# A change to a kernel

A Trainium2 kernel in Tile for eight cores. Each change is traced through the code before it is run; then its result is given, and at the end why.

## The inputs

From the reference program:

~~~python
kernel_name = 'mk_decoder_postln_d1_seqx_r8_f606eb'
~~~

The reference program's inputs, by name, type and shape, before any split over the cores:

~~~text
x: bfloat16 [1, 1024, 128]
ctx_1024: bfloat16 [1, 6404, 128]
L0_attn_qkv_w: bfloat16 [128, 384]
L0_attn_qkv_b: bfloat16 [384]
L0_attn_proj_w: bfloat16 [128, 128]
L0_attn_proj_b: bfloat16 [128]
L0_ffn_gate_w: bfloat16 [8, 128]
L0_ffn_w13_weight: bfloat16 [8, 512, 128]
L0_ffn_w2_weight: bfloat16 [8, 128, 256]
~~~

## The kernel

This version passes the check below.

~~~python
from contextlib import ExitStack
import concourse.bass as bass
from concourse import mybir
from concourse.masks import make_identity
F32 = mybir.dt.float32
F32R = mybir.dt.float32r
F16 = mybir.dt.float16
BF16 = mybir.dt.bfloat16
AF = mybir.ActivationFunctionType
ALU = mybir.AluOpType
AX = mybir.AxisListType
ET = mybir.EngineType
PSUM = bass.MemoryType.PSUM
N = 1024
F = 6404
FM = 6400
NCH = 51
E = 8
SCALE = 8.0 ** -0.5
BETA = 0.89
def input_shard_spec():
    return {}
def kernel(tc, ins, outs):
    nc = tc.nc
    x, ctx = ins["x"], ins["ctx_1024"]
    out = outs[0]
    with (
        tc.tile_pool(name="const", bufs=1) as cp,
        tc.tile_pool(name="work", bufs=1) as wp,
        tc.tile_pool(name="pp", bufs=3) as pp,
        tc.tile_pool(name="gp", bufs=5) as gp,
        tc.tile_pool(name="po", bufs=2, space=PSUM) as po,
        tc.tile_pool(name="pm", bufs=2, space=PSUM) as pm,
        tc.manual_schedule(engines={ET.PE, ET.Activation, ET.DVE, ET.Pool}),
        ExitStack() as es,
    ):
        ps_cm = tc.tile_pool(name="ps", bufs=2, space=PSUM)
        ps = ps_cm.__enter__()
        def mtile(shape, dt=F32, name="m"):
            return pm.tile(shape, dt, name=name, tag="m")
        pid = nc.vector.partition_id()
        xT = cp.tile([128, 1, N], BF16, name="xT")
        nc.sync.dma_start_transpose(out=xT[:], in_=x[0])
        wqkv = cp.tile([128, 384], BF16, name="wqkv")
        nc.scalar.dma_start(out=wqkv[:], in_=ins["L0_attn_qkv_w"][:, :])
        bq = cp.tile([1, 384], BF16, name="bq")
        nc.scalar.dma_start(out=bq[:], in_=ins["L0_attn_qkv_b"][:].unsqueeze(0))
        wpj = cp.tile([128, 128], BF16, name="wpj")
        bp = cp.tile([1, 128], BF16, name="bp")
        bvc = cp.tile([128, 1], BF16, name="bvc")
        gw = cp.tile([128, 8], BF16, name="gw")
        ctxT = cp.tile([128, 1, NCH * 128], BF16, name="ctxT")
        ctxb = cp.tile([128, NCH, 128], BF16, name="ctxb")
        w13T = cp.tile([128, 1, E * 512], BF16, name="w13T")
        w2T = cp.tile([128, 2, E * 128], BF16, name="w2T")
        nc.sync.dma_start_transpose(out=ctxT[:, :, 0:FM], in_=ctx[0, 0:FM])
        nc.sync.dma_start(out=wpj[:], in_=ins["L0_attn_proj_w"][:, :])
        nc.sync.dma_start(out=bp[:], in_=ins["L0_attn_proj_b"][:].unsqueeze(0))
        nc.sync.dma_start(out=bvc[:], in_=ins["L0_attn_qkv_b"][256:384].unsqueeze(1))
        for k in range(5):
            nc.sync.dma_start(
                out=ctxb[:, 10 * k:10 * k + 10, :],
                in_=ctx[0, 1280 * k:1280 * (k + 1)].rearrange("(c p) h -> p c h", p=128),
            )
        idf = cp.tile([128, 128], F32, name="idf")
        make_identity(nc, idf[:])
        tiny = cp.tile([1, 2], F32, name="tiny")
        nc.vector.memset(tiny[:], 0.0)
        warm = cp.tile([128, 256], BF16, name="warm")
        nc.vector.memset(warm[:], 0.0)
        v3 = wp.tile([128, 8, 16, 32], BF16, name="v3")
        nc.gpsimd.memset(v3[:, :, :, 16:32], 1.0)
        nc.scalar.activation(tiny[:, 0:1], tiny[:, 1:2], AF.Exp)
        wt = ps.tile([128, 2, 512], F32, name="wt", tag="s")
        for k in range(13):
            nc.tensor.matmul(wt[:, 0, 0:256], lhsT=warm[:, 0:128], rhs=warm[:, 0:256], start=True, stop=True)
        dirs = cp.tile([128, 2, 8], F32, name="dirs")
        dtmp = [dirs[:, 0], cp.tile([128, 8], F32, name="dt0")[:], cp.tile([128, 8], F32, name="dt1")[:], dirs[:, 1]]
        nc.vector.tensor_reduce(out=dirs[:, 0], in_=idf[:].rearrange("p (g d) -> p d g", d=8), axis=AX.X, op=ALU.add)
        g16 = cp.tile([128, 16], F32, name="g16")
        nc.vector.tensor_reduce(out=g16[:], in_=idf[:].rearrange("p (g d) -> p g d", d=8), axis=AX.X, op=ALU.add)
        for b in range(3):
            a = dtmp[b].rearrange("p (x s y) -> p x s y", s=2, y=1 << b)
            r = dtmp[b + 1].rearrange("p (x s y) -> p x s y", s=2, y=1 << b)
            nc.gpsimd.tensor_add(r[:, :, 0], a[:, :, 0], a[:, :, 1])
            nc.gpsimd.tensor_sub(r[:, :, 1], a[:, :, 0], a[:, :, 1])
        nc.gpsimd.tensor_scalar(dirs[:, 1], dirs[:, 1], 8.0 ** -0.5, None, ALU.mult)
        hb = cp.tile([128, 2, 4, 16], F32, name="hb")
        g4 = g16[:].rearrange("p (t l i) -> p t l i", t=2, l=2)
        dflat = dirs[:].rearrange("p s m -> p (s m)")
        for t in range(2):
            nc.gpsimd.tensor_mul(hb[:, t], dflat.unsqueeze(1).to_broadcast([128, 4, 16]),
                                 g4[:, t, 0, :].unsqueeze(2).to_broadcast([128, 4, 16]))
        lmk = cp.tile([128, 1], F32, name="lmk")
        nc.vector.tensor_reduce(out=lmk[:], in_=g4[:, :, 1, :], axis=AX.XY, op=ALU.add)
        m4 = cp.tile([128, 4], F32, name="m4")
        nc.vector.tensor_reduce(out=m4[:], in_=g4.rearrange("p t l i -> p i t l"), axis=AX.XY, op=ALU.add)
        nml = cp.tile([128, 1], F32, name="nml")
        nc.vector.tensor_scalar_mul(nml[:], lmk[:], -1.0)
        m0 = cp.tile([128, 1], F32, name="m0")
        nc.vector.tensor_scalar(m0[:], lmk[:], -1.0, 1.0, ALU.mult, ALU.add)
        g8 = cp.tile([128, 8], F32, name="g8")
        nc.vector.tensor_reduce(out=g8[:], in_=idf[:].rearrange("p (g m) -> p g m", m=16), axis=AX.X, op=ALU.add)
        bc = cp.tile([128, 2, 2, 4, 8], BF16, name="bc")
        nc.vector.memset(bc[:], 0.0)
        nc.vector.tensor_scalar_mul(bc[:, :, 1, :, 0], g8[:].rearrange("p (t i) -> p t i", t=2), -BETA / 128.0)
        m4f = cp.tile([128, 4, 128], BF16, name="m4f")
        nc.vector.tensor_copy(m4f[:], m4[:].unsqueeze(2).to_broadcast([128, 4, 128]))
        ones = cp.tile([1, 128], BF16, name="ones")
        nc.vector.memset(ones[:], 1.0)
        wq0 = cp.tile([128, 4, 2, 32], BF16, name="wq0")
        nc.vector.memset(wq0[:, :, 1, :], 0.0)
        bq0 = cp.tile([1, 4, 2, 32], BF16, name="bq0")
        nc.vector.memset(bq0[:], 0.0)
        ni0 = cp.tile([128, 128], BF16, name="ni0")
        nc.vector.tensor_scalar(ni0[:], idf[:], m0[:], -1.0, ALU.mult, ALU.mult)
        wk2 = cp.tile([128, 4, 2, 32], BF16, name="wk2")
        wq2 = cp.tile([128, 4, 2, 32], BF16, name="wq2")
        bq2 = cp.tile([1, 4, 2, 32], BF16, name="bq2")
        wq_v = wqkv[:, 0:128].rearrange("p (a c) -> p a c", a=4)
        wk_v = wqkv[:, 128:256].rearrange("p (a c) -> p a c", a=4)
        bq_v = bq[:, 0:128].rearrange("p (a c) -> p a c", a=4)
        for l in range(2):
            nc.vector.tensor_copy(wk2[:, :, l, :], wk_v)
            nc.vector.tensor_copy(wq2[:, :, l, :], wq_v)
            nc.scalar.copy(bq2[:, :, l, :], bq_v)
        nc.scalar.copy(bq0[:, :, 0, :], bq_v)
        def fl(t):
            return t[:].rearrange("p (u t) l c -> p u (t l c)", u=2)
        wk2f, wq2f, wq0f, bq2f, bq0f = fl(wk2), fl(wq2), fl(wq0), fl(bq2), fl(bq0)
        xo = cp.tile([128, 128], BF16, name="xo")
        nc.vector.tensor_copy(xo[:], xT[:, 0, :].rearrange("p (t r) -> p t r", r=8)[:, :, bass.ds(pid, 1)].rearrange("p t r -> p (t r)"))
        nc.vector.tensor_copy(wq0[:, :, 0, :], wq_v)
        onef = cp.tile([128, 128], F32, name="onef")
        mhalf = cp.tile([128, 1], F32, name="mhalf")
        idb = cp.tile([128, 128], BF16, name="idb")
        def late_constants():
            nc.gpsimd.memset(ctxb[:, 50, :], 0.0)
            nc.gpsimd.memset(ctxT[:, 0, FM:], 0.0)
            nc.gpsimd.memset(mhalf[:], -0.5)
            nc.gpsimd.memset(onef[:], 1.0)
            nc.gpsimd.tensor_copy(idb[:], idf[:])
            nc.sync.dma_start(out=ctxb[0:4, 50, :], in_=ctx[0, FM:F])
            with nc.allow_non_contiguous_dma(reason="four columns"):
                nc.sync.dma_start(out=ctxT[:, 0, FM:F], in_=ctx[0, FM:F].rearrange("a b -> b a"))
                nc.sync.dma_start(out=gw[:], in_=ins["L0_ffn_gate_w"][:, :].rearrange("e h -> h e"))
            nc.sync.dma_start_transpose(out=w13T[:], in_=ins["L0_ffn_w13_weight"].rearrange("e i h -> (e i) h"))
            nc.sync.dma_start_transpose(out=w2T[:], in_=ins["L0_ffn_w2_weight"].rearrange("e h i -> (e h) i"))
        kk = wp.tile([128, 2, N], BF16, name="kk")
        kk2 = wp.tile([128, 2, N], BF16, name="kk2")
        qq1 = wp.tile([128, 2, 4, 128], BF16, name="qq1")
        qq2 = wp.tile([128, 2, 4, 128], BF16, name="qq2")
        qh = [wp.tile([128, 128], BF16, name=f"qh{u}") for u in range(2)]
        aq = [wp.tile([128, 128], BF16, name=f"aq{u}") for u in range(2)]
        qz = [wp.tile([128, 128], BF16, name=f"qz{u}") for u in range(2)]
        wc = [wp.tile([128, 128], BF16, name=f"wc{u}") for u in range(2)]
        ma = [wp.tile([128, 1], F32, name=f"ma{u}") for u in range(2)]
        bcf = bc[:].rearrange("p t l i d -> p (t l i d)")
        hbf = hb[:].rearrange("p t i m -> p (t i m)")
        def kproj_mm(u, lo, hi):
            kp = mtile([128, hi - lo], name="kp")
            nc.tensor.matmul(kp[:], lhsT=wk2f[:, u, :], rhs=xT[:, 0, lo:hi], start=True, stop=True)
            return kp
        def khigh(kp, n, eng):
            kh = pp.tile([128, 512], BF16, name="kh")
            if eng is nc.scalar:
                nc.scalar.copy(kh[:, 0:n], kp[:])
            else:
                nc.vector.tensor_copy(kh[:, 0:n], kp[:])
            return kh
        def ksplit(u, lo, hi, kp, kh):
            n = hi - lo
            nc.vector.scalar_tensor_tensor(
                out=kk[:, u, lo:hi], in0=kh[:, 0:n], scalar=nml[:], in1=kp[:], op0=ALU.mult, op1=ALU.add)
            nc.gpsimd.tensor_scalar(kk2[:, u, lo:hi], kh[:, 0:n], m0[:], lmk[:], ALU.mult, ALU.add)
        def kproj(u, lo, hi):
            kp = kproj_mm(u, lo, hi)
            ksplit(u, lo, hi, kp, khigh(kp, hi - lo, nc.vector))
        def kscale(u, kp):
            nc.vector.tensor_reduce(out=ma[u][:], in_=kp[:], axis=AX.X, op=ALU.add, apply_absolute_value=True)
            nc.vector.tensor_scalar(wc[u][:], hbf, ma[u][:], None, ALU.mult)
        def vproj(b):
            vp = mtile([128, 4, 128], name="vp")
            for k in range(4):
                c = 4 * b + k
                nc.tensor.matmul(vp[:, k, :], lhsT=xT[:, 0, 128 * c:128 * (c + 1)], rhs=wqkv[:, 256:384], start=True, stop=True)
            vv = vp[:].rearrange("p c (h d) -> p c h d", d=8)
            sl = slice(4 * b, 4 * b + 4)
            nc.vector.tensor_copy(v3[:, sl, :, 0:8], vv)
            nc.vector.tensor_sub(v3[:, sl, :, 8:16], vv, v3[:, sl, :, 0:8])
        def qproj(u, pool):
            pq = pool.tile([128, 128], F32, name="pq", tag="o" if pool is po else "m")
            nc.tensor.matmul(pq[:], lhsT=wq2f[:, u, :], rhs=xo[:], start=True, stop=False)
            nc.tensor.matmul(pq[:], lhsT=bq2f[:, u, :], rhs=ones[:], start=False, stop=True)
            return pq
        def qsize(u, pool):
            hq = pool.tile([128, 128], F32, name="hq", tag="o" if pool is po else "m")
            nc.tensor.matmul(hq[:], lhsT=wc[u][:], rhs=qh[u][:], start=True, stop=True)
            nc.scalar.activation(aq[u][:], hq[:], AF.Abs)
        def zmat(u, pool):
            z = pool.tile([128, 128], F32, name="z", tag="o" if pool is po else "m")
            nc.tensor.matmul(z[:], lhsT=wq0f[:, u, :], rhs=xo[:], start=True, stop=False)
            nc.tensor.matmul(z[:], lhsT=bq0f[:, u, :], rhs=ones[:], start=False, stop=False)
            nc.tensor.matmul(z[:], lhsT=ni0[:], rhs=qh[u][:], start=False, stop=False)
            nc.tensor.matmul(z[:], lhsT=bcf, rhs=aq[u][:], start=False, stop=True)
            return z
        def expand(dst, src, u):
            nc.vector.tensor_mul(dst[:, u], src[u][:].unsqueeze(1).to_broadcast([128, 4, 128]), m4f[:])
        def S_half(s, u, c, w):
            a, b = ((kk, qq1), (kk2, qq2))[w]
            for t in range(2):
                nc.tensor.matmul(
                    s[:, t, :], lhsT=a[64 * t:64 * t + 64, u, 128 * c:128 * c + 128],
                    rhs=b[64 * t:64 * t + 64, u].rearrange("p i q -> p (i q)"),
                    start=(w == 0), stop=(w == 1))
        def S(u, c):
            s = ps.tile([128, 2, 512], F32, name="s", tag="s")
            S_half(s, u, c, 0)
            S_half(s, u, c, 1)
            return s
        def EXP(s):
            p = pp.tile([128, 2, 512], F16, name="p")
            nc.scalar.activation(p[:], s[:], AF.Exp, scale=SCALE)
            return p
        ops = [None, None]
        def PV(u, c, p):
            if c == 0:
                ops[u] = po.tile([128, 2, 128], F32, name="op", tag="o")
            for t in range(2):
                for i in range(4):
                    nc.tensor.matmul(
                        ops[u][32 * i:32 * i + 32, t, :], lhsT=v3[:, c, 8 * u + 4 * t + i, :],
                        rhs=p[:, t, 128 * i:128 * i + 128],
                        start=(c == 0 and t == 0), stop=(c == 7 and t == 1), skip_group_check=True)
        o = wp.tile([128, 128], F32, name="o")
        def epilogue(u):
            raw = [pp.tile([128, 128], F32, name=f"raw{t}") for t in range(2)]
            tp = mtile([128, 8, 32], name="tp")
            for t in range(2):
                nc.vector.tensor_copy(raw[t][:], ops[u][:, t])
                nc.tensor.transpose(tp[:, 4 * t:4 * t + 4, :], raw[t][:], idf[:])
            if u == 1:
                warm_up(2)
            rd = wp.tile([128, 8], F32, name=f"rd{u}")
            nc.vector.reciprocal(rd[:], tp[:, :, 16])
            t1 = pp.tile([128, 8, 8], F32, name="t1")
            nc.vector.tensor_reduce(out=t1[:], in_=tp[:, :, 0:16].rearrange("p h (s d) -> p h d s", s=2), axis=AX.X, op=ALU.add)
            nc.vector.tensor_mul(o[:, 64 * u:64 * u + 64].rearrange("p (h d) -> p h d", d=8), t1[:],
                                 rd[:].unsqueeze(2).to_broadcast([128, 8, 8]))
        spool = [ps, 1024]
        def warm_up(n):
            wt = spool[0].tile([128, spool[1]], F32, name="wt", tag="s")
            for k in range(n):
                nc.tensor.matmul(wt[:, 0:256], lhsT=warm[:, 0:128], rhs=warm[:, 0:256], start=True, stop=True)
        kp0 = kproj_mm(0, 0, 128)
        pq0 = qproj(0, po)
        kscale(0, kp0)
        kh0 = khigh(kp0, 128, nc.scalar)
        nc.scalar.copy(qh[0][:], pq0[:])
        ksplit(0, 0, 128, kp0, kh0)
        late_constants()
        qsize(0, pm)
        z0 = zmat(0, po)
        expand(qq1, qh, 0)
        nc.scalar.copy(qz[0][:], z0[:])
        kp0 = kproj_mm(0, 128, 512)
        kh0 = khigh(kp0, 384, nc.scalar)
        s_of, p_of = {}, {}
        s_of[0] = ps.tile([128, 2, 512], F32, name="s", tag="s")
        S_half(s_of[0], 0, 0, 0)
        expand(qq2, qz, 0)
        S_half(s_of[0], 0, 0, 1)
        ksplit(0, 128, 512, kp0, kh0)
        vproj(0)
        s_of[1] = S(0, 1)
        def q1():
            pq1 = qproj(1, pm)
            nc.scalar.copy(qh[1][:], pq1[:])
        def k1a():
            kp = kproj_mm(1, 0, 128)
            kh = khigh(kp, 128, nc.vector)
            kscale(1, kp)
            ksplit(1, 0, 128, kp, kh)
        def k1b():
            qsize(1, pm)
        def k1c():
            z1 = zmat(1, pm)
            nc.vector.tensor_copy(qz[1][:], z1[:])
        cs = wp.tile([128, 8], F32, name="cs")
        cjk = wp.tile([128, 1408], BF16, name="cjk")
        def cmax(k):
            nc.vector.tensor_reduce(out=cs[:, k:k + 1], in_=ctxb[:, 10 * k:10 * k + 10, :].rearrange("p c h -> p (c h)"),
                                    axis=AX.X, op=ALU.max, apply_absolute_value=True)
        def csquare():
            nc.scalar.activation(cjk[:], ctxb[:, 40:NCH, :].rearrange("p c h -> p (c h)"), AF.Square, accum_out=cs[:, 4:5])
        def cbound():
            c4 = wp.tile([128, 4], F32, name="c4")
            nc.vector.tensor_mul(c4[:], cs[:, 0:4], cs[:, 0:4])
            nc.vector.tensor_reduce(out=cs[:, 5:6], in_=c4[:], axis=AX.X, op=ALU.max)
            nc.vector.scalar_tensor_tensor(out=cs[:, 6:7], in0=cs[:, 5:6], scalar=128.0, in1=cs[:, 4:5], op0=ALU.mult, op1=ALU.add)
        units = [(u, c) for u in range(2) for c in range(8)]
        side = {
            0: lambda: kproj(0, 512, 1024),
            1: lambda: q1(),
            2: lambda: vproj(1),
            3: lambda: k1a(),
            4: lambda: (k1b(), expand(qq1, qh, 1)),
            5: lambda: (k1c(), kproj(1, 128, 512)),
            6: lambda: (expand(qq2, qz, 1), kproj(1, 512, 1024)),
            8: lambda: cmax(0),
            9: lambda: epilogue(0),
            10: lambda: cmax(1),
            11: lambda: cmax(2),
            12: lambda: cmax(3),
        }
        for n in range(16):
            p_of[n] = EXP(s_of[n])
            if n + 1 >= 2 and n + 1 < 16:
                s_of[n + 1] = S(*units[n + 1])
            if n >= 1:
                PV(*units[n - 1], p_of[n - 1])
            if n in side:
                side[n]()
        bvb = wp.tile([128, 128], BF16, name="bvb")
        nc.gpsimd.tensor_copy(bvb[:], bvc[:].to_broadcast([128, 128]))
        gwf = wp.tile([128, 8], F32, name="gwf")
        nc.gpsimd.tensor_copy(gwf[:], gw[:])
        PV(*units[15], p_of[15])
        csquare()
        warm_up(2)
        epilogue(1)
        y = po.tile([128, 128], F32, name="y", tag="o")
        nc.tensor.matmul(y[:], lhsT=xo[:], rhs=idb[:], start=True, stop=False)
        nc.tensor.matmul(y[:], lhsT=bvb[:], rhs=wpj[:], start=False, stop=False)
        nc.tensor.matmul(y[:], lhsT=ones[:], rhs=bp[:], start=False, stop=False)
        warm_up(3)
        nc.scalar.activation(tiny[:, 0:1], tiny[:, 1:2], AF.Gelu_apprx_tanh)
        oT = mtile([128, 128], name="oT")
        nc.tensor.transpose(oT[:], o[:], idf[:])
        warm_up(3)
        oh = wp.tile([128, 128], BF16, name="oh")
        ol = wp.tile([128, 128], BF16, name="ol")
        cbound()
        nc.scalar.copy(oh[:], oT[:])
        nc.vector.tensor_sub(ol[:], oT[:], oh[:])
        nc.tensor.matmul(y[:], lhsT=oh[:], rhs=wpj[:], start=False, stop=False)
        nc.tensor.matmul(y[:], lhsT=ol[:], rhs=wpj[:], start=False, stop=True)
        ca = mtile([128, 1], name="ca")
        nc.tensor.matmul(ca[:], lhsT=onef[:], rhs=cs[:, 6:7], start=True, stop=True)
        warm_up(11)
        ps_cm.__exit__(None, None, None)
        px = es.enter_context(tc.tile_pool(name="px", bufs=4, space=PSUM))
        spool[:] = [px, 512]
        def layernorm(src, dst, between=None):
            st = pp.tile([128, 6], F32, name="st")
            nc.vector.bn_stats(st[:], src)
            mv = pp.tile([128, 2], F32, name="mv")
            nc.vector.bn_aggr(mv[:], st[:])
            ve = pp.tile([128, 1], F32, name="ve")
            nc.vector.tensor_scalar_add(ve[:], mv[:, 1:2], 1e-5)
            rs = pp.tile([128, 1], F32, name="rs")
            nc.gpsimd.tensor_tensor(rs[:], ve[:], mhalf[:], ALU.pow)
            xc = pp.tile([128, 128], F32, name="xc")
            nc.vector.tensor_scalar_sub(xc[:], src, mv[:, 0:1])
            if between is not None:
                between()
            nc.vector.tensor_scalar_mul(dst, xc[:], rs[:])
        al = wp.tile([128, 1], F32, name="al")
        ia = wp.tile([128, 1], F32, name="ia")
        def hscale():
            ci = wp.tile([128, 1], F32, name="ci")
            nc.vector.tensor_scalar_max(ci[:], ca[:], 1e-30)
            nc.vector.reciprocal(ci[:], ci[:])
            nc.vector.tensor_scalar(al[:], ci[:], 450.0, 1.0, ALU.mult, ALU.min)
            nc.vector.reciprocal(ia[:], al[:])
        x1 = wp.tile([128, 128], F32, name="x1")
        layernorm(y[:], x1[:])
        x1T = mtile([128, 128], name="x1T")
        nc.tensor.transpose(x1T[:], x1[:], idf[:])
        xh = wp.tile([128, 128], BF16, name="xh")
        xl = wp.tile([128, 128], BF16, name="xl")
        warm_up(2)
        nc.scalar.copy(xh[:], x1T[:])
        nc.vector.tensor_sub(xl[:], x1T[:], xh[:])
        hscale()
        acc = po.tile([128, 128], F32, name="acc", tag="o")
        nu = (NCH + 3) // 4
        def S2(k):
            n = min(4, NCH - 4 * k)
            s = px.tile([128, 4, 128], F32, name="s2", tag="s")
            order = ([(w, j) for w in range(2) for j in range(n)] if k == 0
                     else [(w, j) for j in range(n) for w in range(2)])
            for w, j in order:
                c = 4 * k + j
                nc.tensor.matmul(s[:, j, :], lhsT=ctxT[:, 0, 128 * c:128 * c + 128], rhs=(xh, xl)[w][:],
                                 start=(w == 0 and (j == 0 or k > 0)), stop=(w == 1), skip_group_check=(k == 0))
            return s
        def GH(k, s):
            n = min(4, NCH - 4 * k)
            g = gp.tile([128, 4, 128], F32, name="g")
            nc.scalar.activation(g[:, 0:n], s[:, 0:n], AF.Gelu_apprx_tanh)
            h = gp.tile([128, 4, 128], F16, name="h")
            nc.vector.scalar_tensor_tensor(out=h[:, 0:n], in0=s[:, 0:n], scalar=al[:], in1=g[:, 0:n],
                                           op0=ALU.mult, op1=ALU.mult)
            return h
        def AV(k, h):
            n = min(4, NCH - 4 * k)
            for j in range(n):
                c = 4 * k + j
                nc.tensor.matmul(acc[:], lhsT=h[:, j, :], rhs=ctxb[:, c, :], start=(c == 0), stop=(c == NCH - 1))
        hk = {}
        for k in range(nu + 3):
            if k < nu:
                hk[k] = GH(k, S2(k))
            if k >= 3:
                AV(k - 3, hk[k - 3])
        nc.scalar.activation(tiny[:, 0:1], tiny[:, 1:2], AF.Silu)
        y2 = wp.tile([128, 128], F32, name="y2")
        warm_up(14)
        nc.vector.scalar_tensor_tensor(out=y2[:], in0=acc[:], scalar=ia[:], in1=x1[:], op0=ALU.mult, op1=ALU.add)
        x2 = wp.tile([128, 128], F32, name="x2")
        layernorm(y2[:], x2[:])
        ev = wp.tile([128, 8, 128], BF16, name="ev")
        with tc.collective(replica_groups=[list(range(8))], shared_outs=[ev[:]], sems=1) as cc:
            (recv,) = cc.sems
            x2T = mtile([128, 128], name="x2T")
            nc.tensor.transpose(x2T[:], x2[:], idf[:])
            warm_up(2)
            x2b = wp.tile([128, 128], BF16, name="x2b")
            x2f = wp.tile([128, 128], F32, name="x2f")
            nc.scalar.copy(x2b[:], x2T[:])
            nc.vector.tensor_copy(x2f[:], x2T[:])
            gus, sis, acs, oes, tes = {}, {}, {}, {}, {}
            def GU(e):
                gus[e] = px.tile([128, 4, 128], F32, name="gu", tag="s")
                for j in range(4):
                    col = e * 512 + 128 * j
                    nc.tensor.matmul(gus[e][:, j, :], lhsT=w13T[:, 0, col:col + 128], rhs=x2b[:], start=True, stop=True)
            def SILU(e):
                sis[e] = gp.tile([128, 2, 128], F32, name="si")
                nc.scalar.activation(sis[e][:], gus[e][:, 0:2, :], AF.Silu)
            def MUL(e):
                acs[e] = gp.tile([128, 2, 128], BF16, name="ac")
                nc.vector.tensor_mul(acs[e][:], gus[e][:, 2:4, :], sis[e][:])
            def OE(e):
                if e % 2 == 0:
                    oe = po.tile([128, 2, 128], F32, name="oe", tag="o")
                    oes[e], oes[e + 1] = oe[:, 0], oe[:, 1]
                for j in range(2):
                    nc.tensor.matmul(oes[e], lhsT=acs[e][:, j, :], rhs=w2T[:, j, 128 * e:128 * e + 128],
                                     start=(j == 0), stop=(j == 1))
            def SCL(e):
                tes[e] = gp.tile([128, 128], BF16, name="te")
                nc.scalar.activation(tes[e][:], oes[e], AF.Copy, scale=cw[:, e:e + 1])
            def SUM(e):
                nc.tensor.matmul(ym[:], lhsT=idb[:], rhs=tes[e][:], start=(e == 0), stop=(e == 5))
            GU(0)
            lg = mtile([128, 8], name="lg")
            nc.tensor.matmul(lg[:], lhsT=x2f[:], rhs=gwf[:], start=True, stop=True)
            GU(1)
            GU(2)
            GU(3)
            ym = mtile([128, 128], name="ym")
            for e in range(4):
                SILU(e)
            lg3 = lg[:].rearrange("p (g e) -> p g e", e=2)
            lp = wp.tile([128, 4, 2], F32, name="lp")
            nc.vector.tensor_copy(lp[:], lg3)
            gm8 = wp.tile([128, 4, 2], F32, name="gm8")
            nc.vector.tensor_max(gm8[:], lp[:, :, 0:1].to_broadcast([128, 4, 2]), lp[:, :, 1:2].to_broadcast([128, 4, 2]))
            gt = wp.tile([128, 8], F32, name="gt")
            nc.vector.max(gt[:], gm8[:].rearrange("p g e -> p (g e)"))
            mk = wp.tile([128, 8], F32, name="mk")
            nc.vector.tensor_scalar(mk[:], gm8[:].rearrange("p g e -> p (g e)"), gt[:, 2:3], -1e30, ALU.is_lt, ALU.mult)
            lm = wp.tile([128, 8], F32, name="lm")
            nc.vector.tensor_add(lm[:], lp[:].rearrange("p g e -> p (g e)"), mk[:])
            MUL(0)
            t8 = wp.tile([128, 8], F32, name="t8")
            nc.vector.max(t8[:], lm[:])
            MUL(1)
            df = wp.tile([128, 1], F32, name="df")
            nc.vector.tensor_sub(df[:], t8[:, 0:1], t8[:, 1:2])
            th = wp.tile([128, 1], F32, name="th")
            nc.scalar.activation(th[:], df[:], AF.Tanh, scale=0.5)
            MUL(2)
            c2 = wp.tile([128, 8], F32, name="c2")
            nc.vector.tensor_scalar(c2[:], lm[:], t8[:, 1:2], None, ALU.is_ge)
            MUL(3)
            w2s = wp.tile([128, 1], F32, name="w2s")
            nc.vector.tensor_scalar(w2s[:], th[:], -0.5, 0.5, ALU.mult, ALU.add)
            c1 = wp.tile([128, 8], F32, name="c1")
            nc.vector.tensor_scalar(c1[:], lm[:], t8[:, 0:1], th[:], ALU.is_ge, ALU.mult)
            cw = wp.tile([128, 8], F32, name="cw")
            nc.vector.scalar_tensor_tensor(out=cw[:], in0=c2[:], scalar=w2s[:], in1=c1[:], op0=ALU.mult, op1=ALU.add)
            for e in range(4):
                GU(e + 4)
                OE(e)
                SILU(e + 4)
                MUL(e + 4)
            for e in range(4):
                SCL(e)
            SUM(0)
            SUM(1)
            OE(4)
            OE(5)
            SUM(2)
            SUM(3)
            OE(6)
            OE(7)
            for e in range(4, 6):
                SCL(e)
                SUM(e)
            ya = wp.tile([128, 128], F32, name="ya")
            nc.vector.tensor_add(ya[:], ym[:], x2[:])
            yb = wp.tile([128, 128], F32, name="yb")
            nc.vector.scalar_tensor_tensor(out=yb[:], in0=oes[6], scalar=cw[:, 6:7], in1=ya[:], op0=ALU.mult, op1=ALU.add)
            y3 = wp.tile([128, 128], F32, name="y3")
            nc.vector.scalar_tensor_tensor(out=y3[:], in0=oes[7], scalar=cw[:, 7:8], in1=yb[:], op0=ALU.mult, op1=ALU.add)
            x3 = wp.tile([128, 128], BF16, name="x3")
            layernorm(y3[:], x3[:])
            cc.remote_dma_broadcast_einops(ev[:], x3[:], remote_sem=recv, repeat="R p f -> S p R f")
            cc.wait_inc(recv, 16, acquire=[ev[:]])
        nc.sync.dma_start(out=out[0].rearrange("(p r) f -> p r f", r=8), in_=ev[:])
~~~

## The check

Each version is built for the chip and then run in the instruction-level simulator with its race detector on. The run must end, and the outputs must be finite and agree with the reference within bounds. A version can fail by a data race, a semaphore race, a deadlock, NaN or inf, wrong values, a read of memory that it has not written, or a refusal by the build. The simulator fills memory that was never written with NaN and refuses most reads of bytes that still belong to an earlier tile. Tile gives a tile its slot at its first write; tiles of one tag take their slots in the order in which the code first writes them, while other ready work may be reordered; a deadlock over slots is found when the kernel is built. The race detector takes semaphore waits and drains, with what follows from them, as order. Queue order serves between TensorE's matmuls and transposes, except in the row-tile case below; on another engine it does not order a compute instruction's write after an earlier compute instruction's read, whatever the distance. It also counts as data races, when nothing orders them, two engines on one PSUM bank and 32-partition quadrant, reads included; two matmuls from different row tiles of one tiling mode into one bank and quadrant; and two Pool instructions in which different Q7 cores both read or both write the same 16 partitions, the cores being counted from each operand's start partition. A wait on an engine's compute instruction covers its earlier compute instructions. Most reads of SBUF or PSUM bytes last written under another tensor's name are refused, padding included.

## Change 1, to the kernel above

~~~diff
--- before.py
+++ after.py
@@ -18,6 +18,8 @@
 E = 8
 SCALE = 8.0 ** -0.5
 BETA = 0.89
+DEN_LO = 1e3
+DEN_HI = 1e8
 def input_shard_spec():
     return {}
 def kernel(tc, ins, outs):
@@ -233,6 +235,7 @@
                         rhs=p[:, t, 128 * i:128 * i + 128],
                         start=(c == 0 and t == 0), stop=(c == 7 and t == 1), skip_group_check=True)
         o = wp.tile([128, 128], F32, name="o")
+        safe = wp.tile([128, 16], F32, name="safe")
         def epilogue(u):
             raw = [pp.tile([128, 128], F32, name=f"raw{t}") for t in range(2)]
             tp = mtile([128, 8, 32], name="tp")
@@ -243,10 +246,15 @@
                 warm_up(2)
             rd = wp.tile([128, 8], F32, name=f"rd{u}")
             nc.vector.reciprocal(rd[:], tp[:, :, 16])
+            dn = wp.tile([128, 8], F32, name=f"dn{u}")
+            nc.vector.tensor_copy(dn[:], tp[:, :, 16])
             t1 = pp.tile([128, 8, 8], F32, name="t1")
             nc.vector.tensor_reduce(out=t1[:], in_=tp[:, :, 0:16].rearrange("p h (s d) -> p h d s", s=2), axis=AX.X, op=ALU.add)
             nc.vector.tensor_mul(o[:, 64 * u:64 * u + 64].rearrange("p (h d) -> p h d", d=8), t1[:],
                                  rd[:].unsqueeze(2).to_broadcast([128, 8, 8]))
+            dc = wp.tile([128, 8], F32, name=f"dc{u}")
+            nc.vector.tensor_scalar(dc[:], dn[:], DEN_LO, DEN_HI, ALU.max, ALU.min)
+            nc.vector.tensor_tensor(safe[:, 8 * u:8 * u + 8], dc[:], dn[:], ALU.is_equal)
         spool = [ps, 1024]
         def warm_up(n):
             wt = spool[0].tile([128, spool[1]], F32, name="wt", tag="s")
@@ -347,6 +355,8 @@
         nc.tensor.matmul(y[:], lhsT=ol[:], rhs=wpj[:], start=False, stop=True)
         ca = mtile([128, 1], name="ca")
         nc.tensor.matmul(ca[:], lhsT=onef[:], rhs=cs[:, 6:7], start=True, stop=True)
+        nsafe = mtile([1, 16], name="nsafe")
+        nc.tensor.matmul(nsafe[:], lhsT=onef[:, 0:1], rhs=safe[:], start=True, stop=True)
         warm_up(11)
         ps_cm.__exit__(None, None, None)
         px = es.enter_context(tc.tile_pool(name="px", bufs=4, space=PSUM))
@@ -361,9 +371,9 @@
             rs = pp.tile([128, 1], F32, name="rs")
             nc.gpsimd.tensor_tensor(rs[:], ve[:], mhalf[:], ALU.pow)
             xc = pp.tile([128, 128], F32, name="xc")
-            nc.vector.tensor_scalar_sub(xc[:], src, mv[:, 0:1])
             if between is not None:
                 between()
+            nc.vector.tensor_scalar_sub(xc[:], src, mv[:, 0:1])
             nc.vector.tensor_scalar_mul(dst, xc[:], rs[:])
         al = wp.tile([128, 1], F32, name="al")
         ia = wp.tile([128, 1], F32, name="ia")
@@ -374,7 +384,54 @@
             nc.vector.tensor_scalar(al[:], ci[:], 450.0, 1.0, ALU.mult, ALU.min)
             nc.vector.reciprocal(ia[:], al[:])
         x1 = wp.tile([128, 128], F32, name="x1")
-        layernorm(y[:], x1[:])
+        nsum = wp.tile([1, 1], F32, name="nsum")
+        unsafe = wp.tile([1, 1], mybir.dt.int32, name="unsafe")
+        def count():
+            nc.vector.tensor_reduce(out=nsum[:], in_=nsafe[:], axis=AX.X, op=ALU.add)
+            nc.vector.tensor_scalar(unsafe[:], nsum[:], -1.0, 2048.0, ALU.mult, ALU.add)
+        layernorm(y[:], x1[:], count)
+        flag = nc.values_load(unsafe[0:1, 0:1], engines=(ET.PE, ET.Activation, ET.DVE, ET.Pool), min_val=0, max_val=2048,
+                              skip_runtime_bounds_check_because="2048 minus a count of at most 2048 ones")
+        with tc.If(flag != 0, preferred_fallthrough_block=False):
+            for h in range(16):
+                u, t, i = h // 8, h // 4 % 2, h % 4
+                rows = slice(64 * t, 64 * t + 64)
+                sx = [px.tile([128, 512], F32, name="sx", tag="s") for _ in range(2)]
+                for b in range(2):
+                    for w, (ka, qa) in enumerate(((kk, qq1), (kk2, qq2))):
+                        nc.tensor.matmul(sx[b][:], lhsT=qa[rows, u, i, :], rhs=ka[rows, u, 512 * b:512 * b + 512],
+                                         start=(w == 0), stop=(w == 1))
+                mx = pp.tile([128, 4], F32, name="mx")
+                for b in range(2):
+                    nc.vector.tensor_reduce(out=mx[:, b:b + 1], in_=sx[b][:], axis=AX.X, op=ALU.max)
+                nc.vector.tensor_max(mx[:, 2:3], mx[:, 0:1], mx[:, 1:2])
+                nc.vector.tensor_scalar_mul(mx[:, 3:4], mx[:, 2:3], -SCALE)
+                pr = gp.tile([128, 2, 512], F32, name="pr")
+                pt = gp.tile([128, 2, 512], F16, name="pt")
+                for b in range(2):
+                    nc.scalar.activation(pr[:, b, :], sx[b][:], AF.Exp, bias=mx[:, 3:4], scale=SCALE)
+                for b in range(2):
+                    tx = px.tile([128, 512], F32, name="tx", tag="s")
+                    for k in range(4):
+                        nc.tensor.transpose(tx[:, 128 * k:128 * k + 128], pr[:, b, 128 * k:128 * k + 128], idf[:])
+                    nc.vector.tensor_copy(pt[:, b, :], tx[:])
+                ox = mtile([128, 32], name="ox")
+                for c in range(8):
+                    nc.tensor.matmul(ox[:], lhsT=pt[:, c // 4, 128 * (c % 4):128 * (c % 4) + 128], rhs=v3[:, c, h, :],
+                                     start=(c == 0), stop=(c == 7))
+                rx = pp.tile([128, 1], F32, name="rx")
+                nc.vector.reciprocal(rx[:], ox[:, 16:17])
+                os = pp.tile([128, 8], F32, name="os")
+                nc.vector.tensor_reduce(out=os[:], in_=ox[:, 0:16].rearrange("p (s d) -> p d s", s=2), axis=AX.X, op=ALU.add)
+                nc.vector.tensor_scalar_mul(o[:, 8 * h:8 * h + 8], os[:], rx[:])
+            yx = mtile([128, 128], name="yx")
+            oTx = mtile([128, 128], name="oTx")
+            nc.tensor.transpose(oTx[:], o[:], idf[:])
+            nc.scalar.copy(oh[:], oTx[:])
+            nc.vector.tensor_sub(ol[:], oTx[:], oh[:])
+            for k, (a, b) in enumerate(((xo, idb), (bvb, wpj), (ones, bp), (oh, wpj), (ol, wpj))):
+                nc.tensor.matmul(yx[:], lhsT=a[:], rhs=b[:], start=(k == 0), stop=(k == 4))
+            layernorm(yx[:], x1[:])
         x1T = mtile([128, 128], name="x1T")
         nc.tensor.transpose(x1T[:], x1[:], idf[:])
         xh = wp.tile([128, 128], BF16, name="xh")
~~~

### Trace

1. The hunks, in order.
   - Constants `DEN_LO`, `DEN_HI`.
   - `safe`, [128,16] F32 in `wp`.
   - `epilogue` gains `dn{u}`, `dc{u}` and three DVE operations, one reading PSUM tile `tp`.
   - `nsafe`, a [1,16] PSUM tile of tag "m" (2 slots), written by a one-column matmul.
   - In `layernorm`, `between()` moves ahead of the `xc` subtraction.
   - `nsum`, `unsafe` (int32), `count()`, a register load on four engines, and a `tc.If` body with `sx`/`tx` (tag "s" of `px`, 4 slots), `pr`/`pt` (`gp`, 5), `mx`, `rx`, `os` (`pp`, 3), and `ox`, `yx`, `oTx` (tag "m"). It rewrites `o`, `oh`, `ol`, `x1`.

2. Is `safe` fully written before its read? `epilogue(0)` writes columns 0:8 and `epilogue(1)` writes 8:16, each on 128 partitions. Both precede `nc.tensor.matmul(nsafe[:], lhsT=onef[:, 0:1], rhs=safe[:]...)`. `dn` comes from `tp[:, :, 16]`, written by the two transposes over heads 0:4 and 4:8. `onef` is set in `late_constants`. Both matmul operands are F32 in SBUF and the output is 64 bytes of one bank, so the read is covered.

3. The arithmetic of the count: `is_equal` gives 1.0 where the clamped value equals the original. Each column sums to at most 128, and 16 columns give 2048, exact in fp32. `nsum * -1 + 2048` is 0 when all are safe and lies in 0..2048 otherwise. It is written as int32 from an fp32 computation. A NaN or inf denominator fails the equality and adds to the unsafe count.

4. Slots of tag "m" on the main path. `tp` of `epilogue(1)` and `oT` are written, then `ca` takes the slot `tp` left. `nsafe` needs the slot of `oT`, whose readers `nc.scalar.copy(oh...)` and `nc.vector.tensor_sub(ol...)` come before it in the code. The PE's earlier `ol` matmul already depends on them. Two slots are then full: `ca` and `nsafe`.

5. `ca` is read only in `hscale()`, after the conditional and after `x1T`. Does the conditional body starve? `nsafe` is last read in `count()`, before `values_load`, so its slot frees.
   - h=0: `ox` takes that slot; its readers are `reciprocal` and `tensor_reduce`.
   - h=1: `ox` waits for those reads, which come earlier in DVE order and depend on nothing later. h=8 and h=15 are the same.
   - Then `yx = mtile(...)` is called before `oTx`, but the first write is the transpose into `oTx`, so `oTx` takes the slot. `oh` and `ol` read it. Only then does the k=0 matmul write `yx`, for which the slot has been freed.
   - `x1T` follows once `layernorm(yx[:], x1[:])` has read `yx`.

   One slot suffices because slots come from a pool of free ones. A strict alternation would instead have made `ox` wait for `ca`, but a free-slot allocation is how Tile works.

6. Slots of `px`: each head writes `sx` twice and `tx` twice, four banks. For h=1 the first `sx` needs a release, which comes from the max and Exp reads of h=0, both earlier in order. Banks: 4 (`px`) + 2 (`po`) + 2 (`pm`) = 8. `px` opens after `ps` is closed, and `nsafe` is not in it.

7. Row tiles: for h=0..3 and 8..11 `rows` is 0:64, otherwise 64:128. Can h=3 and h=4 meet in one bank? Within a `sx` tile both matmuls (w=0,1) use the same rows. A reused bank first passes through reads by DVE or ACT, whose release the PE must wait for. The `sx` exchange with `tx` passes through the same releases.

8. PSUM sharing between engines: `sx[b]` is read by DVE (`tensor_reduce` max), then by ACT with `bias=mx[:, 3:4]`. That bias depends on both reductions, so the ACT read follows. `oTx`: ACT writes `oh`, and DVE reads `oTx` together with `oh`, so that dependence orders it. `tx`, `ox` and `yx` are read by DVE alone after the PE. The Trainium skill says two engines on one bank and quadrant collide even when both read; here data dependences separate each pair.

9. Values in the fallback. `sx` = qq1ᵀkk + qq2ᵀkk2, giving [query, key], the transpose of the main path's `s[:, t, 128*i...]`. The shift inside `qz` is the same for all keys of a query, so it cancels. Key 512·b+128·k lands in `pt[:, b, 128*k...]`, and c=4b+k selects `c // 4`, `c % 4`. For h=13, u=1, t=1, i=1, and PV's index 8u+4t+i is 13. `ox` columns 0:8 and 8:16 are high and low parts, and column 16 is the ones column. `o[:, 8*h...]` equals 64u + 8(4t+i). F16 against BF16 operands already occurs in PV. The five `yx` matmuls repeat the terms of `y`. Either direction of the branch yields the right `x1`.

10. Moved `between()`: the earlier calls, `layernorm(y[:], x1[:])` among them, passed nothing. `count` reads `nsafe` and writes two tiny tiles, neither touched by `layernorm`. On the PE `nsafe` precedes the long warm-up, so DVE waits on nothing later.

11. Rewrites in the branch: `o` was read by the `oT` transpose, `oh`/`ol` by the `y` matmuls, and `x1` is overwritten by the same DVE that wrote it. All are tiles, so Tile supplies the waits. Pool's `rs` works on partitions from 0 throughout, so each Q7 core keeps its own 16.

12. Space: `pr` is 4096 bytes × 5 and `pt` 2048 × 5, about 30 KiB more per partition. The large residents (`ctxT`, `ctxb` 13056 each, `w13T` 8192, `v3` 8192, `w2T` 4096, the `gp` and `pp` buffers) leave the sum far below about 208 KiB.

13. The branch and its engines: the body uses PE, ACT, DVE and Pool, exactly the list given to `values_load`. SP has no work inside. How `values_load` and `flag != 0` are emitted is not printed. If the branch is skipped, the later tiles in `px` still follow the old `ps` reads: the Exp results those reads produced fed the PE's own PV matmuls.

14. Weighing: no certain fault emerges. The riskiest new access is `ox` and then `yx` in tag "m" while `ca` stays live. It closes because `nsafe` frees its slot in `count()` and the transpose into `oTx` is written before `yx`. The residual risk is the conditional's construction and slot state across it. The forecast is that the version passes.

Verdict before the run: it passes the check (chance of passing: 77 in 100).

### Result

The version deadlocked.

~~~text
concourse.bass_interp.DeadlockException: Deadlock detected!
Tile ox_723 (needed by I-695, BassTileConditionalBlock from kernel.py::395) is waiting for a slot of tag 'm' of pool 'pm' (bufs=2); only 1 of that tag's slots is held (by ca_651), but this control-flow block can't start until as many are free as its body uses.
If the tiles on a line above must be live at the same time, raise bufs= for their tag or give some of them another tag.
Core 0, ins I-1374, InstMatmult from kernel.py::436 deadlocked waiting for instruction I-1372, InstTensorScalarPtr from kernel.py::377 to complete in instruction I-1374
Core 0, ins I-1374, InstMatmult from kernel.py::436 deadlocked waiting for instruction I-695, BassTileConditionalBlock from kernel.py::395 to start in instruction I-1374
Core 0, ins I-1374, InstMatmult from kernel.py::436 deadlocked waiting for instruction I-1357, InstMatmult from kernel.py::433 to start in instruction I-1374
Core 0, ins I-1378, InstMatmult from kernel.py::262 deadlocked waiting for instruction I-1333, InstMatmult from kernel.py::416 to start in instruction I-1378
Core 0, ins I-1378, InstMatmult from kernel.py::262 deadlocked waiting for instruction I-1374, InstMatmult from kernel.py::436 to start in instruction I-1378
Core 0, ins I-1379, InstMatmult from kernel.py::262 deadlocked waiting for instruction I-1378, InstMatmult from kernel.py::262 to start in instruction I-1379
Core 0, ins I-1379, InstMatmult from kernel.py::262 deadlocked waiting for instruction I-1333, InstMatmult from kernel.py::416 to start in instruction I-1379
Core 0, ins I-1380, InstTensorCopy from kernel.py::440 deadlocked waiting for instruction I-1374, InstMatmult from kernel.py::436 to complete in instruction I-1380
Core 0, ins I-1380, InstTensorCopy from kernel.py::440 deadlocked waiting for instruction I-695, BassTileConditionalBlock from kernel.py::395 to start in instruction I-1380
Core 0, ins I-1380, InstTensorCopy from kernel.py::440 deadlocked waiting for instru
~~~

## Trying a fix

The message says that tile `ox_723` wants a slot of tag 'm' in pool 'pm', that `ca_651` alone holds one of the two, and that the conditional block at line 395 cannot start until as many slots are free as its body uses. The body uses both: `oTx` is still to be read when `yx` joins it. But `ca` is read only in `hscale()`, called after `x1T` and so after the block. The block waits for that read, and the read stands behind the block in DVE order. The later lines, such as 436 (`x1T` transpose) and 440 (`xh` copy), are consequences; the last is cut. The new `tc.If` set this off. Trace step 5 allocated inside the arm slot by slot and missed the entry rule. A repair can release `ca` before the block. Calling `hscale()` ahead of `values_load` does so without more PSUM, whose eight banks are full.

~~~diff
--- before.py
+++ after.py
@@ -391,4 +391,5 @@
             nc.vector.tensor_scalar(unsafe[:], nsum[:], -1.0, 2048.0, ALU.mult, ALU.add)
         layernorm(y[:], x1[:], count)
+        hscale()
         flag = nc.values_load(unsafe[0:1, 0:1], engines=(ET.PE, ET.Activation, ET.DVE, ET.Pool), min_val=0, max_val=2048,
                               skip_runtime_bounds_check_because="2048 minus a count of at most 2048 ones")
@@ -440,5 +441,4 @@
         nc.scalar.copy(xh[:], x1T[:])
         nc.vector.tensor_sub(xl[:], x1T[:], xh[:])
-        hscale()
         acc = po.tile([128, 128], F32, name="acc", tag="o")
         nu = (NCH + 3) // 4
~~~

`hscale()` needs only `ca`, whose matmul precedes the block, and writes `ci`, `al` and `ia`, which the arm never touches. With `ca` and `nsafe` both read, two slots of 'm' are free at entry, and the arm holds at most two. The four `px` slots are unused before it. No tile or bank is added. What remains is a fault the deadlock hid, in the register load, the fallback's values or races around the branch; none is visible, so passing is likely. Chance of passing: 84 in 100.

The patched version passed the check.

The run confirms that calling `hscale()` before the block ends the deadlock, and nothing hidden behind it failed; the output does not show whether the fallback arm was entered, and the patched version was not run on a chip. One reason given before the run does not hold by the code's order: both reads of `oTx` stand before the first write of `yx`, so those two tiles need not be live together. That the body needs both slots follows from the message, since one free slot of two did not suffice. The patch cures the fault and keeps the whole change. It gives up the place of the four DVE operations of `hscale()` behind the `xl` subtraction: they now precede the branch. Calling `hscale()` inside `count()` looks equally possible, untested.

## Why change 1 failed

The deciding rule comes from the message: a control-flow block starts only when as many slots of a tag are free "as its body uses"; the number is not printed, but with `bufs=2` and only `ca` holding a slot it must be two. Before the change no block stood between the write of `ca` and its read. `x1T` claimed a single slot at its own first write, the one that `oT` had left, so `ca` could stay live beside it until `hscale()`.

On a chip. The build stops while the instructions are being ordered, so no program exists and nothing reaches a chip.

The trace in hindsight. Step 5 visited the right place and closed it wrongly: "One slot suffices because slots come from a pool of free ones." It walked `ox`, `oTx` and `yx` slot by slot inside the branch, and did not check how many slots a `tc.If` body, which is scheduled as one discrete unit, needs free before it starts.

The printed lines gave the rest. Step 5 itself says `ca` is read only in `hscale()`, "after the conditional and after `x1T`", and 'pm' has `bufs=2`. A body with several names of tag 'm' beside one tile live across it was the thing to question.

Step 14 repeated the same closure, naming this access as the riskiest and clearing it because `nsafe` frees its slot in `count()`. That frees just one slot. Step 14 named slot state across the branch only as a residual risk, and no step asked how many slots of 'm' the block needs free at its start. The patched version passed with the same tiles in the same tag, and only the operations of `hscale()`, with the read of `ca`, moved.

To carry over. When a change adds a `tc.If` body that allocates from a tag, count the slots held at block entry by tiles whose last reader comes after the block, and check that the rest cover every slot of that tag that the body uses, because the block must have them free before it starts; do not count on reuse inside the body to bring that number down to one.
